# A change to a kernel

A Trainium2 kernel in raw Bass. Each change is traced through the code before it is run; then its result is given, and at the end why.

## The inputs

The reference program's inputs, by name, type and shape:

~~~text
L0_attn_x: float32 [4, 1024, 128]
L0_attn_conv_w: float32 [3, 128]
L0_attn_W_bc: float32 [128, 32]
L0_attn_b_bc: float32 [32]
L0_attn_W_dt: float32 [128, 8]
L0_attn_b_dt: float32 [8]
L0_attn_W_dtp: float32 [8, 128]
L0_attn_b_dtp: float32 [128]
L0_attn_A_log: float32 [128, 16]
L0_attn_Dcoeff: float32 [128]
L0_ffn_w_gate: float32 [352, 128]
L0_ffn_w_up: float32 [352, 128]
L0_ffn_w_down: float32 [128, 352]
~~~

## The kernel

This version passes the check below. Parts that the changes do not touch are left out, as marked.

~~~python
import concourse.bass as bass
from concourse import mybir
from contextlib import ExitStack
fp32 = mybir.dt.float32
bf16 = mybir.dt.bfloat16
u16 = mybir.dt.uint16
ALU = mybir.AluOpType
ACT = mybir.ActivationFunctionType
AX = mybir.AxisListType
BATCH, LENGTH, D = 4, 1024, 128
N = 16
RANK = 8
INNER = 352
UNIT = 512
UNITS = BATCH * LENGTH // UNIT
TILES = UNIT // 128
STATES = 4
E = 128 // STATES
QUADS = D // E
SETS = N // STATES
GROUPS = SETS * QUADS
BLOCK = 16
# ... lines 23 to 26 left out
DECAYS = 3
# ... lines 28 to 34 left out
X1 = 3
EXPONENT, MAGIC = 0x7F80, 1.5 * 2.0 ** 22
SQUARE_SCALE = 2.0 ** 11 / 2.14
MAGIC_LOW, MAGIC_HIGH = 1.03125 * 2.0 ** 22, 7.0 * 2.0 ** 22
TIE_DOWN = 1.0 - 2.0 ** -23
CODE_SCALE = TIE_DOWN * TIE_DOWN
HIDDEN_SCALE = 2.0
AT = {
    "pe x": 0, "pe conv": (1, 2), "pe z": 4, "pe B": (11, 15, 3, 7), "pe C": (7, 8, 9, 10),
    "pe sum": (7, 11, 15, 2), "pe r": 2, "pe xq": 13, "pe tiles": 14, "pe hq": 2, "pe down": (5, 6),
    "act x": 1, "act tanh": 3, "act dt": 5, "act C": (8, 9, 10, 11),
    "act r": 3, "act r variance": 3, "act x1": 5, "act xq": 13, "act tiles": 14, "act hq": 3,
    "act variance": 8, "act y": 11, "act x square": 9, "act h square": 8,
# ... lines 48 to 53 left out
NEAR = {**AT, "pe xq": 12, "pe tiles": 13, "act xq": 13, "act tiles": 14, "dve tiles": 16}
# ... lines 55 to 63 left out
class Unit:
    def __init__(self, first):
        self.first = first
    def at(self, each, more=0):
        return self.first * each + more
    def nth(self, each, more=0):
        return self.first // 2 * each + more
    def beyond(self, n):
        return self.first >= n
# ... lines 73 to 80 left out
class Order:
    def __init__(self, engine, semaphore, per_unit):
        self.engine, self.semaphore, self.per_unit = engine, semaphore, per_unit
    def unit(self, u):
        self.u, self.n = u, 0
    def mark(self, instruction):
        self.n += 1
        return instruction.then_inc(self.semaphore, 1)
    def need(self, n=None):
        self.engine.wait_ge(self.semaphore, self.u.at(self.per_unit, self.n if n is None else n))
def over(t, n):
    return t.rearrange("p (a t) -> p a t", a=1).broadcast_to([t.shape[0], n, t.shape[1]])
def build(nc, x, conv_w, w_bc, b_bc, w_dt, b_dt, w_dtp, b_dtp, a_log, dcoeff, w_gate, w_up, w_down, out):
# ... lines 94 to 97 left out
    with ctx:
# ... lines 99 to 103 left out
        def sem(name):
            return ctx.enter_context(nc.semaphore(name))
# ... lines 106 to 112 left out
        wz = sb("wz", [D, D])
# ... lines 114 to 133 left out
        u_feat = [sb(f"u_feat{h}", [128, UNIT]) for h in range(2)]
# ... lines 135 to 145 left out
        norm_bufs = [(sb(f"var{n}", [128, TILES]), sb(f"var_eps{n}", [128, TILES]), sb(f"rstd{n}", [128, TILES]))
                     for n in range(2)]
        x1 = [sb(f"x1_{h}", [128, TILES, D]) for h in range(X1)]
        xq = sb("xq", [128, TILES, D])
# ... lines 150 to 152 left out
        hq = sb("hq", [128, TILES, INNER])
# ... lines 154 to 156 left out
        class Quant:
            def __init__(self, blocks, rows):
                self.amax, self.scale, self.inv = blocks
                self.norm, self.magic = rows
# ... lines 161 to 165 left out
                         [sb(f"{name}_{what}", [128, lines * ROW]) for what in ("scale", "inv")],
# ... lines 167 to 175 left out
        tail_blocks = spare[:, in_use:in_use + TILES * 3 * INNER // BLOCK]\
            .rearrange("p (q n b) -> p q n b", q=TILES, n=3)
        tail_norm, tail_magic, tail_hq = (
# ... lines 179 to 181 left out
        ps_decay = [pb(f"ps_decay{j}", [128, UNIT]) for j in range(DECAYS)]
        ps_b = pb("ps_b", [128, UNIT])
        ps_y = pb("ps_y", [128, UNIT])
# ... lines 185 to 201 stand in the diff
                t = states[s.first % 2]
                k %= t.shape[1]
                return t[:, k:k + n, :]
# ... lines 205 to 208 left out
        def gate_bank(f, i):
            return near_gate[i] if f.first == UNITS - 2 else ps_f1
        def up_bank(f, i):
            return near_up[i] if f.first == UNITS - 2 else ps_f2
        taps_in = sem("taps_in")
        z_in = sem("z_in")
        vec_in = sem("vec_in")
        alog_in = sem("alog_in")
# ... lines 217 to 222 stand in the diff
        db_half = sem("db_half")
        w_magic_done = sem("w_magic_done")
        w_code_order = sem("w_code_order")
        selectors = sem("selectors")
# ... lines 227 to 246 left out
        scan_done = sem("scan_done")
# ... lines 248 to 255 left out
        rstd_done = [sem(f"rstd_done{n}") for n in range(2)]
        x1_done = sem("x1_done")
# ... lines 258 to 265 left out
        hidden_done = sem("hidden_done")
# ... lines 267 to 274 left out
        down_mm = sem("down_mm")
        hq_evac = sem("hq_evac")
        y_done = sem("y_done")
        stored = [sem(f"stored{h}") for h in range(2)]
        code_order = sem("code_order")
# ... lines 280 to 284 left out
        last_hidden = sem("last_hidden")
        last_inv = sem("last_inv")
# ... lines 287 to 304 left out
        def _(sp):
# ... lines 306 to 311 left out
            def load_halo(a, o):
                row = a.at(UNIT, -1 if o else UNIT)
                if a.beyond(2):
                    sp.wait_ge(sum_done, a.at(SETS, 1 - 2 * SETS))
# ... lines 316 to 346 left out
            def store(h, o):
                unit = h.at(1)
                sp.wait_ge(y_done, h.at(1, 1))
# ... lines 350 to 373 left out
        def _(act):
# ... lines 375 to 379 left out
            def decay(s, k, p):
# ... lines 381 to 383 left out
                if s.beyond(1) or BANK_BEFORE[k] >= 0:
                    act.wait_ge(scan_done, s.at(GROUPS, BANK_BEFORE[k] + 1))
                nc.scalar.activation(ps_decay[BANK_OF[k]][:], dt_rep[p][:, c, 0, :], ACT.Exp,
                                     scale=aneg[:, c, m:m + 1]).then_inc(decay_done, 1)
            def head(a):
                act.wait_ge(prep_mm, 1)
                nc.scalar.activation(x_feat[0][:, 1:UNIT + 1], ps_prep[:], ACT.Copy).then_inc(prep_evac, PREP_EVAC)
# ... lines 391 to 396 left out
                for n in range(STATES):
                    rows = slice(n * E, (n + 1) * E)
                    nc.scalar.activation(aneg[rows], aexp[rows].rearrange("p c (m n) -> p n c m", n=STATES)[:, n],
                                         ACT.Copy, scale=-1.0).then_inc(scan_ready, 1)
# ... lines 401 to 403 left out
                nc.scalar.activation(dtx[:, 0, :], ps_prep[:], ACT.Softplus, bias=bz[:]).then_inc(dt_out, 1)
                act.wait_ge(dtx_done, 1)
# ... lines 406 to 417 stand in the diff
                                     bias=bbc_rep[:, 1, m:m + 1]).then_inc(head_c_done, 1)
            def setup_weights(slot):
                if slot == 7:
                    act.wait_ge(wt_ready, 1)
                    nc.scalar.activation(gate_t[:], ps_f1[:, 0:INNER], ACT.Copy, scale=CODE_SCALE).then_inc(wt_taken, 1)
                    act.wait_ge(wt_ready, 2)
                    nc.scalar.activation(up_t[:], ps_f2[:, 0:INNER], ACT.Copy, scale=CODE_SCALE).then_inc(wt_taken, 1)
                if slot == 10:
                    act.wait_ge(wt_ready, 3)
                    for j, (_, rows) in enumerate(CHUNKS):
                        nc.scalar.activation(down_t[0:rows, j, :], ps_f1[0:rows, j * D:(j + 1) * D], ACT.Copy,
                                             scale=CODE_SCALE / HIDDEN_SCALE).then_inc(wt_taken, 1)
            def prep(a, o, slot):
                if slot == AT["act x"]:
                    act.wait_ge(prep_mm, a.at(PREP_MM, 1))
                    if a.beyond(2):
                        act.wait_ge(sum_done, a.at(SETS, 1 - 2 * SETS))
                    nc.scalar.activation(x_feat[o][:, 1:UNIT + 1], ps_prep[:], ACT.Copy).then_inc(prep_evac, 1)
                if slot == AT["act tanh"]:
                    act.wait_ge(prep_mm, a.at(PREP_MM, 2))
                    if a.beyond(1):
                        act.wait_ge(u_done, a.at(1))
                    nc.scalar.activation(tanh_c[:], ps_prep[:], ACT.Tanh).then_inc(tanh_done, 1)
                if slot == AT["act dt"]:
                    act.wait_ge(prep_mm, a.at(PREP_MM, 3))
                    act.wait_ge(dtx_done, a.at(1))
                    for c in range(QUADS):
                        act.wait_ge(dt_in[c], a.at(16 * STATES))
                    nc.scalar.activation(dtx[:, 0, :], ps_prep[:], ACT.Softplus, bias=bz[:]).then_inc(dt_out, 1)
                    nc.scalar.activation(ps_prep[:], ps_prep[:], ACT.Softplus, bias=bz[:]).then_inc(dt_done, 1)
                if slot in AT["act C"]:
                    m = AT["act C"].index(slot)
                    act.wait_ge(prep_mm, a.at(PREP_MM, 4 + m))
                    if m == 0 and a.beyond(2):
                        act.wait_ge(product_done, a.at(PAIRS, -PAIRS))
                    nc.scalar.activation(c_rep[o][:, m, :], ps_prep[:], ACT.Identity,
                                         bias=bbc_rep[:, 1, m:m + 1]).then_inc(prep_evac, 1)
            def variance(u, n, tile):
                if u.beyond(1):
                    act.wait_ge(rstd_done[n], u.at(1))
                for i in range(TILES):
                    last = nc.scalar.activation(squares[n][:, i], tile(i), ACT.Square, scale=D ** -0.5,
                                                accum_out=norm_bufs[n][0][:, i:i + 1])
                last.then_inc(var_done[n], 1)
            def r_tile(i):
                return ps_f1[:, i * D:(i + 1) * D]
            def gate(f, slot):
# ... lines 465 to 478 stand in the diff
                if 0 <= slot - places(f)["act tiles"] < TILES:
                    i = slot - places(f)["act tiles"]
                    act.wait_ge(gate_mm, f.at(2 + TILES, 3 + i))
                    if f.beyond(1) or i >= 2:
# ... lines 483 to 488 stand in the diff
                    act.wait_ge(x_magic_done, f.at(1))
                nc.scalar.activation(x_square[:, 0:TILES * D // BLOCK, 0:BLOCK], blocked(norm[:]), ACT.Square,
                                     scale=SQUARE_SCALE).then_inc(x_square_done, 1)
            def square_h(g):
                act.wait_ge(h_norm_done, g.at(1, 1))
                nc.scalar.activation(qh.magic[:], qh.norm[:], ACT.Square, scale=SQUARE_SCALE).then_inc(h_square_done, 1)
            def down(h, o, slot, bank):
                for j in range(len(CHUNKS)):
                    if slot == AT["act hq"] + j:
                        rows = CHUNKS[j][1]
                        act.wait_ge(down_mm, h.at(4, 1 + j))
                        nc.scalar.activation(hq_t[0:rows, j, :], bank[0:rows, :], ACT.Copy).then_inc(hq_evac, 1)
                if slot == AT["act variance"]:
                    act.wait_ge(down_mm, h.at(4, 4))
                    variance(h, 1, lambda i: bank[:, i * D:(i + 1) * D])
                if slot == AT["act y"]:
                    normalised(h, o, lambda i: bank[:, i * D:(i + 1) * D])
            def normalised(h, o, tile, n=1, uses=0):
                act.wait_ge(rstd_done[n], h.at(1, 1 + uses))
                if h.beyond(2):
                    act.wait_ge(stored[o], h.nth(16))
                for i in range(TILES):
                    last = nc.scalar.activation(
                        y_out[o][:, i * D:(i + 1) * D], tile(i), ACT.Copy, scale=norm_bufs[n][2][:, i:i + 1])
                last.then_inc(y_done, 1)
            def step(a, s, f, g, h, p):
                for k in range(GROUPS):
                    at = later(s, a, k, AHEAD, p)
                    if at:
# ... lines 518 to 525 stand in the diff
                    if g is not None:
                        gate(g, k + GROUPS)
                    if a is not None and k == AT["act tanh"]:
                        prep(a, 1 - p, k)
                    if f is not None and k == AT["act r variance"]:
                        act.wait_ge(gate_mm, f.at(2 + TILES, 1))
                        variance(f, 0, r_tile)
                    if f is not None and k == AT["act x square"]:
                        square_x(f, qx.norm)
                    if g is not None and k == AT["act h square"]:
# ... lines 536 to 543 stand in the diff
                def silu(i):
                    act.wait_ge(last_gate_mm, i + 1)
                    if i < 2:
                        act.wait_ge(silu_done, f.at(TILES, i - 1))
                    else:
                        act.wait_ge(last_hidden, i - 1)
                    nc.scalar.activation(gate_tanh[:, i % 2, :], last_gate[i][:, 0:INNER], ACT.Silu)\
                      .then_inc(last_silu, 1)
                def square(i):
                    if i in in_bank:
                        act.wait_ge(end_norm, in_bank.index(i) + 1)
                    else:
                        act.wait_ge(last_norm, on_pool.index(i) + 1)
                    nc.scalar.activation(last_q[i].magic, last_q[i].norm, ACT.Square,
                                         scale=SQUARE_SCALE).then_inc(last_square, 1)
                def evacuate(i):
                    act.wait_ge(last_turned, i + 1)
                    nc.scalar.activation(tail_hq_t[:, i, :], last_turn[i][:, 0:3 * 128], ACT.Copy).then_inc(last_evac, 1)
                def y_of_last(i):
                    return last_down[i][:, 0:D]
                def variance_of_last(i):
                    act.wait_ge(last_down_mm, i + 1)
                    act.wait_ge(rstd_done[0], f.at(1, 1))
                    last = nc.scalar.activation(squares[0][:, i], y_of_last(i), ACT.Square, scale=D ** -0.5,
                                                accum_out=norm_bufs[0][0][:, i:i + 1])
                    if i % 2:
                        last.then_inc(last_var, 1)
                def finish(i):
                    act.wait_ge(last_rstd, i + 1)
                    if i == 0:
                        act.wait_ge(stored[p], f.nth(16))
                    for j in range(2 * i, 2 * i + 2):
                        last = nc.scalar.activation(y_out[p][:, j * D:(j + 1) * D], y_of_last(j), ACT.Copy,
# ... lines 577 to 585 stand in the diff
                for i in range(TILES):
# ... lines 587 to 601 stand in the diff
                square(0)
                down(h, p, AT["act variance"], ps_prep)
                square(1)
                act.wait_ge(var_done[1], h.at(1, 1))
                down(g, 1 - p, AT["act hq"], ps_b)
                down(g, 1 - p, AT["act hq"] + 1, ps_b)
                down(g, 1 - p, AT["act hq"] + 2, ps_b)
                evacuate(0)
                square(2)
                square(3)
# ... lines 612 to 625 stand in the diff
        @block.gpsimd
        def _(pool):
            nc.gpsimd.memset(ident[:], 0.0).then_inc(masks, 1)
# ... lines 629 to 636 left out
            def times_c(s, j, p):
                pool.wait_ge(scan_done, s.at(GROUPS, 2 * j + 2))
# ... lines 639 to 642 left out
                if j % SET_PAIRS == 0 and (s.beyond(1) or j >= PRODUCTS):
                    pool.wait_ge(sum_done, s.at(SETS, (j - PRODUCTS) // SET_PAIRS + 1))
                nc.gpsimd.tensor_tensor(product[:, j % PRODUCTS], groups(s, 2 * j, 2),
                                        over(c_rep[p][:, j // SET_PAIRS, :], 2), ALU.mult).then_inc(product_done, 1)
            def norm(u, n):
# ... lines 648 to 652 left out
                nc.gpsimd.tensor_tensor(rstd[:], var_eps[:], power[:], ALU.pow).then_inc(rstd_done[n], 1)
# ... lines 654 to 661 left out
            def gate(f, slot):
                if slot == AT["pool r norm"]:
                    norm(f, 0)
                if slot == AT["pool x norm"]:
                    pool.wait_ge(x_inv_done, f.at(1, 1))
                    nc.gpsimd.tensor_tensor(blocked(qx.norm[:]), blocked(flat(x1[f.first % X1][:])),
                                            spread_out(qx.inv[:, 0:TILES * D // BLOCK]), ALU.mult).then_inc(x_norm_done, 1)
                if slot == AT["pool xq"]:
                    code_sum(order_x, f, qx, TILES * D, x_magic_done)
                    code_sub(order_x, qx, TILES * D)
                    order_x.need()
                    if f.beyond(1):
                        pool.wait_ge(gate_mm, f.at(2 + TILES, 2 - 2 - TILES))
                    nc.gpsimd.tensor_tensor(blocked(flat(xq[:])), blocked(qx.norm[:]),
                                            spread_out(qx.scale[:, 0:TILES * D // BLOCK]), ALU.mult).then_inc(xq_done, 1)
            def quant(g, slot):
                if slot == AT["pool h norm"]:
                    pool.wait_ge(h_inv_done, g.at(1, 1))
                    nc.gpsimd.tensor_tensor(blocked(qh.norm[:]), blocked(flat(hidden[:])),
                                            spread_out(qh.inv[:]), ALU.mult).then_inc(h_norm_done, 1)
                if slot == AT["pool h sum"]:
                    code_sum(order_h, g, qh, TILES * INNER, h_magic_done)
                if slot == AT["pool h codes"]:
                    code_sub(order_h, qh, TILES * INNER)
                if slot == AT["pool hq"]:
                    order_h.need()
                    if g.beyond(1):
                        pool.wait_ge(down_mm, g.at(4, -1))
                    nc.gpsimd.tensor_tensor(blocked(flat(hq[:])), blocked(qh.norm[:]),
                                            spread_out(qh.scale[:]), ALU.mult).then_inc(hq_done, 1)
# ... lines 692 to 703 left out
            def tail(f, g, h, p):
                def normalise(i):
                    pool.wait_ge(last_inv, on_pool.index(i) + 1)
                    nc.gpsimd.tensor_tensor(blocked(last_q[i].norm), blocked(hidden[:, i, :]),
                                            spread_out(last_q[i].inv), ALU.mult).then_inc(last_norm, 1)
                def code(i):
# ... lines 710 to 714 left out
                    order_last.mark(nc.gpsimd.tensor_tensor(q.norm, q.norm, q.magic, ALU.subtract))
                    order_last.need()
                    nc.gpsimd.tensor_tensor(blocked(tail_hq[:, i]), blocked(q.norm), spread_out(q.scale),
                                            ALU.mult).then_inc(last_hq, 1)
                order_last = Order(pool, last_code_order, POOL_CODES)
                def norm_of_last(i):
                    var, var_eps, rstd = (t[:, 2 * i:2 * i + 2] for t in norm_bufs[0])
                    pool.wait_ge(last_var, i + 1)
# ... lines 723 to 730 stand in the diff
                order_h.mark(nc.gpsimd.tensor_tensor(qh.norm[:], qh.norm[:], qh.magic[:], ALU.subtract))
                normalise(0)
                quant(g, AT["pool hq"])
# ... lines 734 to 737 left out
                pool.wait_ge(x1_done, f.at(1, 1))
# ... lines 739 to 753 left out
        def _(dve):
            setup = Order(dve, setup_order, 0)
# ... lines 756 to 784 left out
            nc.vector.tensor_copy(wz[:], ps_f1[:, 0:D]).then_inc(z_ready, 1)
            nc.vector.tensor_tensor(bz[:], ps_f1[:, D:D + 1], bdtp[:], ALU.add).then_inc(z_ready, 1)
# ... lines 787 to 801 left out
            nc.vector.tensor_scalar(skip_diag[:], ident[:], dskip1[:], None, ALU.mult).then_inc(selectors, 1)
# ... lines 803 to 806 left out
            def quant_op(n, src, dst, b, width, twice=1.0):
                blocks = width // BLOCK
                wide = b is qx or b is qh and width == TILES * INNER
                amax = b.amax[:].rearrange("p a r -> p (a r)") if b is qh else b.amax
# ... lines 811 to 840 left out
                return nc.vector.tensor_tensor(blocked(dst), blocked(norm), spread_out(b.scale[:, 0:blocks]),
                                               ALU.mult)
            def head():
                dve.wait_ge(dt_out, 1)
# ... lines 845 to 851 stand in the diff
                    last = quant_op(n, wraw, wquant, qh, WCOLS)
                    if n < 5:
                        setup.mark(last)
# ... lines 855 to 864 left out
            def times_b(s, m, p):
                dve.wait_ge(b_mm, s.at(SETS, m + 1))
# ... lines 867 to 869 left out
                if s.beyond(1) or m >= DB:
                    dve.wait_ge(scan_done, s.at(GROUPS, QUADS * (m - DB + 1)))
# ... lines 872 to 874 left out
            def scan(s, k, p):
# ... lines 876 to 886 left out
                else:
                    dve.wait_ge(db_done, s.at(SETS, k // QUADS + 1))
                nc.vector.tensor_tensor_scan(
# ... lines 890 to 892 left out
                    op0=ALU.mult, op1=ALU.add).then_inc(scan_done, 1)
            def prep(a, o, slot):
                if slot == AT["dve dtx"]:
                    dve.wait_ge(dt_done, a.at(1))
                    for c in range(QUADS):
                        dve.wait_ge(dt_in[c], a.at(16 * STATES))
                    nc.vector.tensor_tensor(dtx[:, 1, :], ps_prep[:], x_feat[o][:, 1:UNIT + 1],
                                            ALU.mult).then_inc(dtx_done, 1)
            def u_of(a, o):
                dve.wait_ge(tanh_done, a.at(1, 1))
                if a.beyond(2):
                    dve.wait_ge(b_mm, a.at(SETS, -SETS))
# ... lines 905 to 907 left out
            def gate(f, slot, early):
                src = flat(x1[f.first % X1][:])
                for n in [n for n, place in AT["dve x quant"].items() if place == (slot, early)]:
                    if n == 0:
                        order_g.unit(f)
                        dve.wait_ge(x1_done, f.at(1, 1))
# ... lines 914 to 929 left out
                if 0 <= slot - places(f)["dve tiles"] < TILES and not early:
# ... lines 931 to 939 left out
                    nc.vector.tensor_tensor(hidden[:, i, :], hidden[:, i, :], up_bank(f, i)[:, 0:INNER],
                                            ALU.mult).then_inc(hidden_done, 1)
            def quant(g, slot, early):
                for n in [n for n, place in AT["dve h quant"].items() if place == (slot, early)]:
                    if n == 0:
                        order_q.unit(g)
                        dve.wait_ge(hidden_done, g.at(TILES, TILES))
                        if g.beyond(1):
                            dve.wait_ge(hq_done, g.at(1))
                    elif n == 5:
                        dve.wait_ge(h_square_done, g.at(1, 1))
                    else:
                        order_q.need()
                    last = quant_op(9 if n == 5 else n, flat(hidden[:]), None, qh, TILES * INNER, HIDDEN_SCALE)
                    if n == 2:
                        last.then_inc(h_inv_done, 1)
                    elif n == 5:
                        last.then_inc(h_magic_done, 1)
                        assert order_q.n == DVE_QUANT, order_q.n
                    else:
                        order_q.mark(last)
            def times_last_c(s, k):
                j = k // 2
                dve.wait_ge(scan_done, s.at(GROUPS, k + 1))
                dve.wait_ge(prep_evac, s.at(PREP_EVAC, PREP_EVAC))
                dve.wait_ge(sum_done, s.at(SETS, (j - PRODUCTS) // SET_PAIRS + 1))
# ... lines 966 to 992 left out
            def tail(f, g, h, p):
                def amax_of_hidden():
                    src, most = flat(hidden[:]), (TILES - 1) * INNER // BLOCK // ROW
                    dve.wait_ge(hidden_done, g.at(TILES, TILES - 1))
# ... lines 997 to 999 left out
                    dve.wait_ge(hidden_done, g.at(TILES, TILES))
# ... lines 1001 to 1007 left out
                def norm_of_x(src):
                    order_g.unit(f)
                    dve.wait_ge(x1_done, f.at(1, 1))
# ... lines 1011 to 1016 left out
                    nc.vector.reciprocal(last_x_inv, qx.scale[:, 0:TILES * D // BLOCK]).then_inc(x_inv_done, 1)
# ... lines 1018 to 1020 left out
                def codes_of_x(src):
# ... lines 1022 to 1031 left out
                    nc.vector.tensor_tensor(blocked(flat(xq[:])), blocked(last_x_norm[:]),
                                            spread_out(qx.scale[:, 0:TILES * D // BLOCK]), ALU.mult).then_inc(xq_done, 1)
                def held(i):
                    return last_q[i].norm if i in in_bank else hidden[:, i, :]
                def hidden_of_last(i):
# ... lines 1037 to 1040 left out
                    nc.vector.scalar_tensor_tensor(
                        out=held(i), in0=gate_tanh[:, i % 2, :], scalar=HIDDEN_SCALE, in1=last_up[i][:, 0:INNER],
                        op0=ALU.mult, op1=ALU.mult).then_inc(last_hidden, 1)
                    dve.wait_ge(last_hidden, i + 1)
# ... lines 1045 to 1051 left out
                    else:
                        last.then_inc(last_inv, 1)
                def norm_of_last(i):
                    codes.need()
                    quant_op(3, held(i), None, last_q[i], INNER).then_inc(end_norm, 1)
                def magic_of_last(i):
                    dve.wait_ge(last_square, i + 1)
                    quant_op(9, None, None, last_q[i], INNER, HIDDEN_SCALE).then_inc(last_magic, 1)
                def codes_of_last(i):
                    dve.wait_ge(last_square, i + 1)
                    dve.wait_ge(end_norm, in_bank.index(i) + 1)
# ... lines 1063 to 1067 left out
                    quant_op(8, None, tail_hq[:, i], last_q[i], INNER).then_inc(end_hq, 1)
# ... lines 1069 to 1093 left out
        def _(pe):
            pe.wait_ge(masks, 2)
            def head(a):
# ... lines 1097 to 1101 left out
                nc.tensor.matmul(ps_f1[:, 0:D], wdt_t, wdtp, start=True, stop=True)
                nc.tensor.matmul(ps_f1[:, D:D + 1], wdtp, bdt[:], start=True, stop=True).then_inc(z_weights, 1)
                pe.wait_ge(prep_evac, PREP_EVAC)
                pe.wait_ge(z_ready, 2)
                pe.wait_ge(u_done, 1)
# ... lines 1107 to 1113 stand in the diff
                nc.tensor.matmul(ps_y[:], wbc_rep[:, 1, m], u_feat[0][:], start=True, stop=True).then_inc(head_c, 1)
            def setup_weights(slot):
                if slot == 6:
                    pe.wait_ge(wq_ready, 1)
                    pe.wait_ge(z_ready, 2)
                    for i, bank in enumerate((ps_f1, ps_f2)):
# ... lines 1120 to 1131 left out
            def sum_states(s, m, p):
                if m == 0 and s.beyond(1):
                    pe.wait_ge(res_done, s.at(1))
                elif m == 0:
                    pe.wait_ge(head_c_done, SETS)
# ... lines 1137 to 1146 left out
            def prep(a, o, slot):
                if slot == AT["pe x"]:
                    pe.wait_ge(x_in[o], a.nth(16, 16))
                    pe.wait_ge(prep_evac, a.at(PREP_EVAC))
                    if not a.beyond(2):
                        pe.wait_ge(dt_out, 1)
                    for i in range(TILES):
                        last = nc.tensor.transpose(ps_prep[:, i * 128:(i + 1) * 128], x_tok[o][:, i, :], ident[:])
                    last.then_inc(prep_mm, 1)
# ... lines 1156 to 1161 stand in the diff
                        last = nc.tensor.matmul(ps_prep[:], tap_diag[:, tap], x_feat[o][:, tap:tap + UNIT],
                                                start=(tap == 0), stop=(tap == 2))
                    if tap == 2:
                        last.then_inc(prep_mm, 1)
                if slot == AT["pe z"]:
                    pe.wait_ge(u_done, a.at(1, 1))
                    nc.tensor.matmul(ps_prep[:], wz[:], u_feat[o][:], start=True, stop=True).then_inc(prep_mm, 1)
                if slot in AT["pe C"]:
                    m = AT["pe C"].index(slot)
                    if m == 0:
                        pe.wait_ge(dtx_done, a.at(1, 1))
                    else:
                        pe.wait_ge(prep_evac, a.at(PREP_EVAC, 1 + m))
                    nc.tensor.matmul(ps_prep[:], wbc_rep[:, 1, m], u_feat[o][:], start=True, stop=True)\
                      .then_inc(prep_mm, 1)
            def spread_b(u, m, o):
                if u.beyond(1) or m:
                    pe.wait_ge(db_done, u.at(SETS, m))
                nc.tensor.matmul(ps_b[:], wbc_rep[:, 0, m], u_feat[o][:], start=True, stop=True).then_inc(b_mm, 1)
            def gate(f, slot):
# ... lines 1182 to 1191 left out
                if slot == places(f)["pe xq"]:
                    pe.wait_ge(x1_done, f.at(1, 1))
# ... lines 1194 to 1197 left out
                if f.first < UNITS - 2 and 0 <= slot - AT["pe tiles"] < TILES:
# ... lines 1199 to 1203 left out
                    nc.tensor.matmul(ps_f1[:, 0:INNER], xq_t[:, i * 128:(i + 1) * 128], gate_t[:],
                                     start=True, stop=True).then_inc(gate_mm, 1)
                    if i:
                        pe.wait_ge(hidden_done, f.at(TILES, i))
                    elif f.beyond(2):
                        pe.wait_ge(y_done, f.at(1, -1))
                    elif f.beyond(1):
# ... lines 1211 to 1216 stand in the diff
                             (silu_done, f.at(TILES, 1)))[i]
                if i == 0:
                    pe.wait_ge(xq_evac, f.at(1, 1))
                pe.wait_ge(*gate_free)
                nc.tensor.matmul(near_gate[i][:, 0:INNER], xq_t[:, i * 128:(i + 1) * 128], gate_t[:],
# ... lines 1222 to 1229 stand in the diff
            def project(bank, columns, x1_tile, hq_chunk):
                nc.tensor.matmul(bank[:, columns], ident[:], x1_tile, start=True, stop=False)
                for j, (_, rows) in enumerate(CHUNKS):
# ... lines 1233 to 1235 left out
            def down(h, slot, bank, bank_free=None):
                for j, (start, rows) in enumerate(CHUNKS):
                    if slot == AT["pe hq"] + j:
                        if j == 0:
                            pe.wait_ge(hq_done, h.at(1, 1))
                            if bank_free is not None:
                                pe.wait_ge(*bank_free)
                        else:
                            pe.wait_ge(hq_evac, h.at(3, j))
                        for i in range(TILES):
                            last = nc.tensor.transpose(bank[0:rows, i * 128:(i + 1) * 128],
                                                       hq[:, i, start:start + rows], ident[:])
                        last.then_inc(down_mm, 1)
                if slot in AT["pe down"]:
                    n = AT["pe down"].index(slot)
                    each = TILES // len(AT["pe down"])
                    if n == 0:
                        pe.wait_ge(hq_evac, h.at(3, 3))
                    for i in range(n * each, (n + 1) * each):
                        last = project(bank, slice(i * D, (i + 1) * D), x1[h.first % X1][:, i, :],
                                       lambda j, rows: hq_t[0:rows, j, i * 128:(i + 1) * 128])
                    if i == TILES - 1:
# ... lines 1258 to 1266 stand in the diff
                            spread_b(a, m, 1 - p)
                        if slot == k and m >= 2 and s is not None:
                            spread_b(s, m, p)
                    for m, slot in enumerate(AT["pe sum"]):
                        if slot == k and m < SETS - 1 and s is not None and (a is not None or m < SETS - 2):
                            sum_states(s, m, p)
                        if slot == k and m == SETS - 1 and f is not None:
# ... lines 1274 to 1279 stand in the diff
                        gate(g, k + GROUPS)
                    if f is not None:
                        gate(f, k)
# ... lines 1283 to 1290 stand in the diff
                        prep(a, 1 - p, k)
            def tail(f, g, h, p):
                def sum_of_last():
                    m = SETS - 1
# ... lines 1295 to 1297 left out
                                                product[:, (m * SET_PAIRS + c // 2) % PRODUCTS, c % 2, :],
                                                start=False, stop=True)
# ... lines 1300 to 1306 stand in the diff
                    last.then_inc(last_r_mm, 1)
                def x_of_last():
                    pe.wait_ge(x1_done, f.at(1, 1))
                    pe.wait_ge(xq_done, f.at(1, 1))
                    for i in range(TILES):
                        last = nc.tensor.transpose(last_r[:, i * 128:(i + 1) * 128], xq[:, i, :], ident[:])
# ... lines 1313 to 1321 left out
                def up_of_last(i):
                    up_free = ((hidden_done, f.at(TILES)), (silu_done, f.at(TILES)), (last_hidden, 1), (last_hidden, 2))[i]
                    pe.wait_ge(*up_free)
                    nc.tensor.matmul(last_up[i][:, 0:INNER], xq_t[:, i * 128:(i + 1) * 128], up_t[:],
                                     start=True, stop=True).then_inc(last_up_mm, 1)
                def turn(i):
                    if i in in_bank:
                        pe.wait_ge(end_hq, in_bank.index(i) + 1)
                    else:
                        pe.wait_ge(last_hq, on_pool.index(i) + 1)
                    pe.wait_ge(*((hidden_done, f.at(TILES)), (last_evac, 1), (last_hidden, 4), (last_evac, 2))[i])
                    for j, (start, rows) in enumerate(CHUNKS):
                        last = nc.tensor.transpose(last_turn[i][0:rows, j * 128:(j + 1) * 128],
                                                   tail_hq[:, i, start:start + rows], ident[:])
                    last.then_inc(last_turned, 1)
                def project_tile(i):
                    pe.wait_ge(last_evac, i + 1)
                    if i == 0:
                        pe.wait_ge(last_hidden, 3)
# ... lines 1341 to 1367 stand in the diff
                down(g, AT["pe down"][0], ps_b)
                project_tile(0)
                turn(1)
                down(g, AT["pe down"][1], ps_b)
# ... lines 1372 to 1395 left out
~~~

## The check

Each version is built for the chip and then run in the instruction-level simulator with its race detector on. The run must end, and the outputs must be finite and agree with the reference within bounds. A version can fail by a data race, a semaphore race, a deadlock, NaN or inf, wrong values, a read of memory that it has not written, or a refusal by the build. The simulator fills memory that was never written with NaN and refuses most reads of bytes that still belong to an earlier tile.

## Change 1, to the kernel above

~~~diff
--- before.py
+++ after.py
@@ -185,17 +185,18 @@
         ps_prep = pb("ps_prep", [128, UNIT])
         ps_f1 = pb("ps_f1", [128, 512])
         ps_f2 = pb("ps_f2", [128, 512])
-        def tail_quant(i, norm):
-            return Quant([tail_blocks[:, i, n, :] for n in range(3)], [norm, tail_magic[:, i, 0:INNER // 2].bitcast(bf16)])
+        def tail_quant(i, norm, amax):
+            return Quant([amax, tail_blocks[:, i, 1, :], tail_blocks[:, i, 2, :]], [norm, tail_magic[:, i, 0:INNER // 2].bitcast(bf16)])
         near_gate = (ps_f1, ps_b, ps_decay[2], ps_f1)
-        near_up = (ps_f2, ps_decay[0], ps_decay[1], ps_f2)
+        near_up = (ps_f2, ps_decay[1], ps_f2, ps_decay[1])
         last_r, last_x_norm, last_x_inv = ps_decay[0], ps_b, ps_y[:, 0:TILES * D // BLOCK]
         last_gate = (ps_b, ps_f1, ps_y, ps_decay[0])
         last_up = (ps_f2, ps_decay[2], ps_f2, ps_decay[2])
         last_turn = (ps_decay[1], ps_decay[1], ps_decay[2], ps_decay[1])
         last_down = (ps_y, ps_f1, ps_f2, ps_decay[0])
         in_bank, on_pool = (1, 3), (0, 2)
-        last_q = [tail_quant(i, last_gate[i][:, 0:INNER] if i in in_bank else tail_norm[:, i]) for i in range(TILES)]
+        last_q = [tail_quant(i, last_gate[i][:, 0:INNER] if i in in_bank else tail_norm[:, i],
+                             last_gate[i][:, INNER:INNER + INNER // BLOCK]) for i in range(TILES)]
         last_states = [states[1][:], dt_rep[0][:].rearrange("p c i t -> p (c i) t"), c_rep[0][:]]
         def groups(s, k, n):
             if s.first < UNITS - 1:
@@ -217,6 +218,7 @@
         w_in = sem("w_in")
         masks = sem("masks")
         conv_order = sem("conv_order")
+        tap_diag_done = sem("tap_diag_done")
         conv_done = sem("conv_done")
         head_c = sem("head_c")
         head_c_done = sem("head_c_done")
@@ -406,12 +408,14 @@
                 act.wait_ge(dt_out, 1)
                 for n in range(STATES):
                     act.dma_start(dt_rep[0][n * E:(n + 1) * E, 1], dtx[E:2 * E]).then_inc(dt_in[1], 16)
+                act.wait_ge(selectors, 1)
+                c_of_first(0)
                 nc.scalar.activation(table_in[:, 2:3], bz[:], ACT.Exp)
                 act.wait_ge(scan_ready, 1 + STATES)
-                act.wait_ge(selectors, 1)
+                c_of_first(1)
                 for k in range(AHEAD):
                     decay(a, k, 0)
-                c_of_first(0)
+                c_of_first(2)
             def c_of_first(m):
                 act.wait_ge(head_c, m + 1)
                 nc.scalar.activation(c_rep[0][:, m, :], ps_y[:], ACT.Identity,
@@ -465,14 +469,6 @@
                 if slot == AT["act r"]:
                     act.wait_ge(sum_done, f.at(SETS, SETS))
                     nc.scalar.activation(r_feat[:], ps_y[:], ACT.Copy).then_inc(res_done, 1)
-                if slot == AT["act x1"]:
-                    act.wait_ge(rstd_done[0], f.at(1, 1))
-                    if f.beyond(X1):
-                        act.wait_ge(down_mm, f.at(4, 4 - 4 * X1))
-                    for i in range(TILES):
-                        last = nc.scalar.activation(x1[f.first % X1][:, i, :], r_tile(i), ACT.Copy,
-                                                    scale=norm_bufs[0][2][:, i:i + 1])
-                    last.then_inc(x1_done, 1)
                 if slot == places(f)["act xq"]:
                     act.wait_ge(gate_mm, f.at(2 + TILES, 2))
                     nc.scalar.activation(xq_t[:], ps_f1[:], ACT.Copy).then_inc(xq_evac, 1)
@@ -483,6 +479,14 @@
                         act.wait_ge(silu_done, f.at(TILES, i - 1))
                     nc.scalar.activation(gate_tanh[:, i % 2, :], gate_bank(f, i)[:, 0:INNER], ACT.Tanh,
                                          scale=0.5).then_inc(tanh_g_done, 1)
+            def x1_of(f):
+                act.wait_ge(rstd_done[0], f.at(1, 1))
+                if f.beyond(X1):
+                    act.wait_ge(down_mm, f.at(4, 4 - 4 * X1))
+                for i in range(TILES):
+                    last = nc.scalar.activation(x1[f.first % X1][:, i, :], r_tile(i), ACT.Copy,
+                                                scale=norm_bufs[0][2][:, i:i + 1])
+                last.then_inc(x1_done, 1)
             def square_x(f, norm):
                 act.wait_ge(x_norm_done, f.at(1, 1))
                 if f.beyond(1):
@@ -518,8 +522,9 @@
                         decay(*at)
                     if s is not None:
                         if not s.beyond(1):
-                            if k < SETS - 1:
-                                c_of_first(k + 1)
+                            if k == 0:
+                                c_of_first(3)
+                                prep(a, 1 - p, AT["act x"])
                             setup_weights(k)
                     if f is not None:
                         gate(f, k)
@@ -536,8 +541,10 @@
                         square_h(g)
                     if h is not None:
                         down(h, 1 - p, k, ps_f2)
-                    if a is not None and k != AT["act tanh"]:
+                    if a is not None and k != AT["act tanh"] and (a.beyond(2) or k != AT["act x"]):
                         prep(a, 1 - p, k)
+                    if f is not None and k == AT["act x1"]:
+                        x1_of(f)
             def tail(f, g, h, p):
                 def r_of_last(i):
                     return last_r[:, i * D:(i + 1) * D]
@@ -577,9 +584,9 @@
                                                     scale=norm_bufs[0][2][:, j:j + 1])
                     last.then_inc(last_y, 1)
                 gate(f, AT["act r"])
-                gate(g, NEAR["act tiles"] + 2)
                 act.wait_ge(last_r_mm, 1)
                 variance(f, 0, r_of_last)
+                gate(g, NEAR["act tiles"] + 2)
                 gate(g, NEAR["act tiles"] + 3)
                 act.wait_ge(rstd_done[0], f.at(1, 1))
                 act.wait_ge(down_mm, f.at(4, 4 - 4 * X1))
@@ -587,15 +594,15 @@
                     last = nc.scalar.activation(x1[f.first % X1][:, i, :], r_of_last(i), ACT.Copy,
                                                 scale=norm_bufs[0][2][:, i:i + 1])
                 last.then_inc(x1_done, 1)
+                down(h, p, AT["act hq"], ps_prep)
                 nc.scalar.activation(table_in[:, 0:1], bz[:], ACT.Silu)
+                down(h, p, AT["act hq"] + 1, ps_prep)
                 square_x(f, last_x_norm)
-                down(h, p, AT["act hq"], ps_prep)
-                down(h, p, AT["act hq"] + 1, ps_prep)
+                down(h, p, AT["act hq"] + 2, ps_prep)
                 square_h(g)
                 act.wait_ge(last_x_mm, 1)
                 nc.scalar.activation(xq_t[:], last_r[:], ACT.Copy).then_inc(xq_evac, 1)
                 silu(0)
-                down(h, p, AT["act hq"] + 2, ps_prep)
                 silu(1)
                 silu(2)
                 silu(3)
@@ -612,14 +619,14 @@
                 evacuate(1)
                 down(h, p, AT["act y"], ps_prep)
                 variance_of_last(0)
+                down(g, 1 - p, AT["act variance"], ps_b)
+                variance_of_last(1)
                 evacuate(2)
                 evacuate(3)
-                variance_of_last(1)
-                down(g, 1 - p, AT["act variance"], ps_b)
+                finish(0)
+                down(g, 1 - p, AT["act y"], ps_b)
                 variance_of_last(2)
-                finish(0)
                 variance_of_last(3)
-                down(g, 1 - p, AT["act y"], ps_b)
                 finish(1)
             head(Unit(0))
             run(step, tail)
@@ -723,8 +730,8 @@
                     nc.gpsimd.tensor_tensor(var_eps, var, eps[:, 0:2], ALU.add).then_inc(last_norm_order, 1)
                     pool.wait_ge(last_norm_order, i + 1)
                     nc.gpsimd.tensor_tensor(rstd, var_eps, power[:, 0:2], ALU.pow).then_inc(last_rstd, 1)
+                quant(h, AT["pool hq"])
                 norm(f, 0)
-                quant(h, AT["pool hq"])
                 quant(g, AT["pool h norm"])
                 order_h.unit(g)
                 pool.wait_ge(h_sum_done, 1)
@@ -845,7 +852,7 @@
                 nc.vector.tensor_tensor(dtx[:, 1, :], dtx[:, 0, :], x_feat[0][:, 1:UNIT + 1], ALU.mult).then_inc(dtx_done, 1)
                 for i in range(3):
                     last = nc.vector.tensor_scalar(tap_diag[:, i], ident[:], half_taps[:, i:i + 1], None, ALU.mult)
-                setup.mark(last)
+                last.then_inc(tap_diag_done, 1)
                 dve.wait_ge(w_in, 16 * 5)
                 for n in range(6):
                     setup.need()
@@ -1107,7 +1114,8 @@
                 nc.tensor.matmul(ps_prep[:], wz[:], u_feat[0][:], start=True, stop=True).then_inc(prep_mm, PREP_MM - 1)
                 pe.wait_ge(selectors, 1)
                 spread_b(a, 0, 0)
-                c_of_first(0)
+                for m in range(3):
+                    c_of_first(m)
             def c_of_first(m):
                 if m:
                     pe.wait_ge(head_c_done, m)
@@ -1156,6 +1164,7 @@
                 if slot in AT["pe conv"]:
                     i = AT["pe conv"].index(slot)
                     if i == 0:
+                        pe.wait_ge(tap_diag_done, 1)
                         pe.wait_ge(prep_evac, a.at(PREP_EVAC, 1))
                         pe.wait_ge(halo_in[o], a.nth(16, 16))
                     for tap in ((0, 1, 2)[i:] if len(AT["pe conv"]) == i + 1 else (i,)):
@@ -1211,6 +1220,10 @@
                         pe.wait_ge(hidden_done, f.at(TILES))
                     nc.tensor.matmul(ps_f2[:, 0:INNER], xq_t[:, i * 128:(i + 1) * 128], up_t[:],
                                      start=True, stop=True).then_inc(up_mm, 1)
+            def keep_busy(f):
+                pe.wait_ge(x1_done, f.at(1, 1))
+                for _ in range(4):
+                    nc.tensor.matmul(ps_f1[:], wz[:], u_feat[0][:], start=True, stop=True)
             def near_gate_of(f, i):
                 before_last = UNITS * GROUPS - GROUPS
                 gate_free = ((xq_evac, f.at(1, 1)), (db_done, UNITS * SETS), (scan_done, before_last + 15),
@@ -1222,8 +1235,8 @@
                                  start=True, stop=True).then_inc(gate_mm, 1)
             def near_up_of(f, i):
                 before_last = UNITS * GROUPS - GROUPS
-                up_free = ((y_done, f.at(1, -1)), (scan_done, before_last + 13), (scan_done, before_last + 16),
-                           (hidden_done, f.at(TILES, 1)))[i]
+                up_free = ((y_done, f.at(1, -1)), (scan_done, before_last + 16), (hidden_done, f.at(TILES, 1)),
+                           (hidden_done, f.at(TILES, 2)))[i]
                 pe.wait_ge(*up_free)
                 nc.tensor.matmul(near_up[i][:, 0:INNER], xq_t[:, i * 128:(i + 1) * 128], up_t[:],
                                  start=True, stop=True).then_inc(up_mm, 1)
@@ -1258,9 +1271,9 @@
                         last.then_inc(down_mm, 1)
             def step(a, s, f, g, h, p):
                 for k in range(GROUPS):
-                    if not s.beyond(1) and k < SETS - 1:
-                        c_of_first(k + 1)
-                    if not s.beyond(1) and k == 3:
+                    if not s.beyond(1) and k == 1:
+                        c_of_first(3)
+                    if not s.beyond(1) and k == 2:
                         spread_b(s, 1, p)
                     for m, slot in enumerate(AT["pe B"]):
                         if slot == k and m < 2 and a is not None:
@@ -1274,6 +1287,8 @@
                             sum_states(f, m, 1 - p)
                     if s is not None and not s.beyond(1):
                         setup_weights(k)
+                    if a is None and k == NEAR["pe xq"]:
+                        keep_busy(f)
                     if a is not None and k == AT["pe conv"][-1]:
                         prep(a, 1 - p, k)
                     if g is not None:
@@ -1283,8 +1298,6 @@
                     if a is None and k == NEAR["pe tiles"]:
                         near_gate_of(f, 0)
                         sum_states(s, SETS - 2, p)
-                        near_up_of(f, 0)
-                        near_gate_of(f, 1)
                     if h is not None:
                         down(h, k, ps_f2, (hidden_done, g.at(TILES, TILES)))
                     if a is not None and k != AT["pe conv"][-1]:
@@ -1300,7 +1313,6 @@
                     last.then_inc(sum_done, 1)
                 def r_of_last():
                     pe.wait_ge(res_done, f.at(1, 1))
-                    pe.wait_ge(hidden_done, g.at(TILES, 2))
                     for i in range(TILES):
                         last = nc.tensor.matmul(last_r[:, i * D:(i + 1) * D], r_feat[:, i * 128:(i + 1) * 128],
                                                 center[:], start=True, stop=True)
@@ -1341,27 +1353,29 @@
                     project(last_down[i], slice(0, D), x1[f.first % X1][:, i, :],
                             lambda j, rows: tail_hq_t[0:rows, i, j * 128:(j + 1) * 128]).then_inc(last_down_mm, 1)
                 sum_of_last()
+                near_up_of(g, 0)
+                near_gate_of(g, 1)
+                r_of_last()
                 near_up_of(g, 1)
                 near_gate_of(g, 2)
-                r_of_last()
                 near_up_of(g, 2)
                 near_gate_of(g, 3)
                 near_up_of(g, 3)
                 down(h, AT["pe hq"], ps_prep, (last_product, QUADS))
                 down(h, AT["pe hq"] + 1, ps_prep)
+                down(h, AT["pe hq"] + 2, ps_prep)
+                down(h, AT["pe down"][0], ps_prep)
                 x_of_last()
-                down(h, AT["pe hq"] + 2, ps_prep)
                 gate_of_last(0)
                 up_of_last(0)
                 gate_of_last(1)
                 up_of_last(1)
                 gate_of_last(2)
                 gate_of_last(3)
-                down(h, AT["pe down"][0], ps_prep)
+                down(h, AT["pe down"][1], ps_prep)
                 up_of_last(2)
-                down(h, AT["pe down"][1], ps_prep)
                 up_of_last(3)
-                down(g, AT["pe hq"], ps_b, (last_hidden, 1))
+                down(g, AT["pe hq"], ps_b, (last_inv, 1))
                 down(g, AT["pe hq"] + 1, ps_b)
                 down(g, AT["pe hq"] + 2, ps_b)
                 turn(0)
~~~

### Trace

1. Hunks in order.
 - `tail_quant` takes `amax` from `last_gate[i][:, 352:374]` (ps_b, ps_f1, ps_y, ps_decay[0]); `near_up` becomes ps_f2, ps_decay[1], ps_f2, ps_decay[1].
 - New semaphore `tap_diag_done`.
 - ACT head: `c_of_first` 0, 1, 2 spread about the decays; in the first step 3 and the early `act x`.
 - `x1` moves to `x1_of` at the end of slot 5.
 - ACT tail: order of tanh tile 2, hq evacuations, variances, finishes.
 - Pool tail: `quant(h)` before `norm(f, 0)`.
 - DVE: `tap_diag` signals the new semaphore instead of `setup`.
 - PE: `c_of_first` order, `spread_b(s, 1)` at k=2, the tap wait, `keep_busy`, new `up_free`, near tile 0 up and tile 1 gate moved to the tail, `r_of_last` loses a wait, `down(h)` earlier, `last_inv` in place of `last_hidden`.

2. Head. PE issues C matmul 0, then waits `head_c_done` 1 and 2 for matmuls 1 and 2. ACT evacuates 0 after `selectors`, 1 after `scan_ready` 5, 2 after the decays. Could a cycle form? PE's `spread_b(a, 0, 0)` precedes all three, so the scan that a decay may wait for has its B. No printed wait closes a loop. `scan_ready` protects `aneg`, which C evacuation 0 does not read; its bias `bbc_rep` is written in lines left out, with `selectors` still ahead of it.

3. First step. ACT at k=0 waits `head_c` 4, which PE raises first thing at k=1. PE at k=0 does only `pe x`, whose `prep_evac` wait is satisfied by the head. PE then waits `head_c_done` 3, given by ACT's head. ACT next evacuates x, and PE's conv at k=1 waits for exactly that. The later `act x` slot is skipped for a=1 by `a.beyond(2) or k != AT["act x"]`, so `prep_evac` counts once. `spread_b(s, 1)` at k=2 precedes m=2 at k=3. `sum_states` at m=0 waits `head_c_done` 4 before reusing ps_y.

4. `tap_diag`: the third instruction increments `tap_diag_done`, and conv's first tap waits 1. `setup.need()` uses the running count, so one mark fewer stays consistent. Lines 855 to 864, which might hold a fixed count, are left out.

5. `x1_of` after `act dt` at k=5. ACT now waits `prep_mm` 3 first, from `pe z` at k=4, which waits `u_done`. A cycle needs DVE to demand `x1_done` before `u_of`; the DVE slots are left out and nothing printed shows that order. `down(h, 5)` needs the third hq transpose, at PE slot 4, which waits for the evacuation at ACT slot 4. The removed waits travel with the block.

6. `keep_busy` at k=12 with f=6: `x1_done` 7 follows ACT's last read of r in ps_f1, and the variance reads precede it on ACT. `wz` and `u_feat[0]` (unit 6) have no writer left, as `a` is None. The output fits one bank. PE's own xq transposes follow at the same slot, with start set on each dummy.

7. Near banks, g=6. Up tile 0: ps_f2 after `y_done` 5, the last unit-4 read. Tile 1: ps_decay[1] after `scan_done` 112+16=128, all scans. Tile 2: ps_f2 after `hidden_done` 25. Tile 3: ps_decay[1] after 26. `turn(0)` takes ps_decay[1] after `hidden_done` 28. Every reuse has its reader counted.

8. `r_of_last` writes ps_decay[0]. The dropped `hidden_done` wait guarded the old `near_up[1]`, which no longer lives there. Remaining readers are scans; `res_done` 8 follows `sum_done` 32, whose sum needs products of groups 12 to 15, hence the scans. Closed.

9. Does the delayed near tile deadlock? ACT at k=15 waits gate tile 1, now on PE after `sum_of_last`. That sum needs the last products, from scans and decays; decays lead ACT's slot, so none is behind k=15. `near_gate_of(g, 1)` waits `db_done` 32, from DVE. PE then waits `res_done` 8, which ACT gives after tile 1. Near gate 3 waits silu of tile 1's predecessor, near up 3 waits `hidden_done` 26: both obtainable. DVE must issue `times_last_c` before hidden tile 0; its place is left out, though near DVE tiles start at slot 16, the tail.

10. Rest of the tail. PE hq 0, 1, 2 and down 0 need ACT evacuations 1 to 3; the third follows `square_x`, fed by DVE from x1, not by PE's `x_of_last`. ACT's `last_x_mm` wait follows the third evacuation. Pool's `quant(h)` needs old codes and `down_mm` 19 only. `variance_of_last(1)` before `evacuate(2)` needs `project_tile(1)`, which needs `last_evac` 2, already given; `turn(2)` waits `last_hidden` 4 and `turn(3)` `last_evac` 2, so neither needs evacuation 2 or 3. `finish(0)` needs `last_var` 1, raised by `variance_of_last(1)` just before it. Tiles 2 and 3 use other columns.

11. New `amax` in PSUM. The Trainium skill lets VectorE write 4-byte elements there, with at most one PSUM tensor input. The bank is 512 columns, so 352+22=374 fits. In the omitted lines of `quant_op`, the scale and inverse stay in SBUF blocks; a second PSUM input is not shown. Reduction of an in-bank tile reads and writes one bank on one engine.

12. Bank conflicts there matter, as the Trainium skill counts any two engines in one bank and quadrant, even at disjoint columns. Tile 0, ps_b: the next PE write waits `last_inv` 1, after the amax is consumed. Tiles 1 and 3: `project_tile` follows `turn`, which follows `end_hq`. Tile 2, ps_y: `project_tile(0)` waits `last_evac` 1 and `last_hidden` 3 only, while amax of tile 2 follows `last_hidden` 3.

13. Is step 12's gap open? `last_evac` 1 follows `turn(0)`, Pool's `last_hq` 1, and presumably DVE's magic of tile 0, itself after `last_square` 1. `square(0)` on ACT follows `silu(3)`. If DVE issues hidden tile 2 before that magic, the chain covers its amax; the DVE order at 1069 to 1093 is left out. PE also does three hq transposes and a projection of g first. The gap is possible, not shown.

14. Weighing. No certain fault appears. The riskiest new access is the tile 2 amax in ps_y against `project_tile(0)`, closed through `pe.wait_ge(last_evac, i + 1)` if DVE's order is the natural one; a data race is the leading alternative, a deadlock from the moved near tile next. The forecast is a pass.

Verdict before the run: it passes the check (chance of passing: 66 in 100).

### Result

The version failed with a data race.

~~~text
PsumBankConflict: PSUM bank conflict (core 0): PE WRITE(ps_y) and the earlier DVE READ(ps_y) both use PSUM bank 4, partitions 0-31, and nothing orders them: the earlier instruction is DVE instruction #347 and engine PE is only synchronized with DVE instructions through #345.
Prior Instruction I-2618 : DVE TensorScalarPtr wait:S[code_order]>=8 out=[dt.float32@states0_set+5914:[[8192, 128], [1, 22]]] in=[dt.float32@ps_y_set+352:[[512, 128], [1, 22]], 0.16666668653488395, 0.000000000002] op0=AluOpType.mult reverse0=False op1=AluOpType.max reverse1=False apply_transpose=False is_tensor_scalar_addr=False is_scalar_tensor_tensor=False is_tensor_tensor_scan=False negate_second_output=False  update:S[code_order]++1
Current Instruction I-3567 :  PE Matmult wait:S[last_hidden]>=3 out=[dt.float32@ps_y_set:[[512, 128], [1, 128]]] in=[dt.float32@x1_1_set:[[512, 128], [1, 128]], dt.float32@ident_set:[[128, 128], [1, 128]]] start_tensor_calc=True stop_tensor_calc=False tile_size=(128, 128) tile_position=(0, 0) 
~~~

## Trying a fix

Step 12 found this fault. The prior instruction, DVE #347, reads tile 2's amax at ps_y column 352. I-3567 is `project_tile(0)`, whose `last_hidden` 3 reaches only #345. The repair needs a count after #347: `last_inv` 2, raised by on-Pool tiles 0 and 2.

~~~diff
--- before.py
+++ after.py
@@ -1350,5 +1350,5 @@
                     pe.wait_ge(last_evac, i + 1)
                     if i == 0:
-                        pe.wait_ge(last_hidden, 3)
+                        pe.wait_ge(last_inv, 2)
                     project(last_down[i], slice(0, D), x1[f.first % X1][:, i, :],
                             lambda j, rows: tail_hq_t[0:rows, i, j * 128:(j + 1) * 128]).then_inc(last_down_mm, 1)
~~~

Tile 2's inverse is computed from the scale that #347 writes, so `last_inv` 2 comes after that read, and after `last_hidden` 3 through DVE's own wait. No printed work between them needs this projection, so a deadlock is unlikely. The other banks wait for `last_inv` 1 or `end_hq`. The risk is a later amax use in the left-out `quant_op` lines, or a second conflict that this one hid. Chance of passing: 83 in 100.

The patched version passed the check.

The pass confirms that `pe.wait_ge(last_inv, 2)` supplies the missing order, and the check finds no second fault under this one; the patched version was not run on a chip. The patch cures the fault and keeps the whole change. `project_tile(0)` may no longer start before tile 2's inverse is done. That the inverse comes from that scale rests on left-out lines.

## Why change 1 failed

The rule is the Trainium skill's PSUM page: two engines that access the same bank and quadrant at the same time collide at any address, disjoint columns included, without arbitration, and a colliding read mostly returns wrong data. Before the change the amax of tile 2 lay in SBUF, so the old wait covered the bank's last reader. A run on the chip is harmed if the two accesses overlap in time; none was made.

The trace in hindsight. Step 12 found the exact pair and step 13 let it go. It reasoned that `last_evac` 1 reaches DVE past tile 2's amax, through "DVE's magic of tile 0", provided DVE issues hidden tile 2 first. That order was never shown, and the message denies that any chain carries PE beyond #345. Step 14 then took the access as closed by `pe.wait_ge(last_evac, i + 1)` "if DVE's order is the natural one", and forecast a pass on it.

The printed code gave a strong hint. The same diff replaces `(last_hidden, 1)` by `(last_inv, 1)` for `ps_b`, because tile 0's amax now sits there past `last_hidden` 1. Tile 2's amax in `ps_y` needs the same step, yet the wait in `project_tile` kept its old signal.

Step 12's closure of `ps_b` through `last_inv` 1 stands. Step 10's "just before it" is inexact, without consequence: `evacuate(2)` and `evacuate(3)` stand between `variance_of_last(1)` and `finish(0)`. The deadlock worry about the moved near tile did not materialise: the patched version keeps that move and passes.

To carry over. When a change moves scratch into a PSUM bank, check every access by another engine, read or write, to that bank in the same 32-partition quadrants, disjoint columns included. Each must be ordered against the scratch's writes and reads: an earlier one before the scratch's first write, a later one after its last read, not just after the reader the bank had before.
